# Batch 2 moved onto the seven-product path: rank products, late base builds and Pool-side x sums rescheduled

A Trainium2 kernel in raw Bass, reviewed for correctness before it was run.

## The reference

~~~python
import numpy as np
import jax
import jax.numpy as jnp
def _softmax(x, axis=-1):
    return jax.nn.softmax(x, axis=axis)
def _gelu(x):
    return jax.nn.gelu(x, approximate=True)
def _silu(x):
    return jax.nn.silu(x)
def _sigmoid(x):
    return jax.nn.sigmoid(x)
def _layernorm(x, axis=-1, eps=1e-05):
    m = jnp.mean(x, axis=axis, keepdims=True)
    v = jnp.var(x, axis=axis, keepdims=True)
    return (x - m) / jnp.sqrt(v + eps)
def _scatter_add(tgt, idx, src, axis=0):
    return tgt.at[idx].add(src)
def _segment_sum(src, seg, n):
    return jax.ops.segment_sum(src, seg, n)
kernel_name = 'mk_cond_resid_d2_seqx_r2_cde14d'
def setup_inputs(seed: int=0):
    np.random.seed(seed)
    _w = jnp.asarray
    def _rec_inputs():
        import jax
        import jax.numpy as jnp
        _rk = jax.random.key(seed)
        x = -0.0002928 + 1 * jax.random.normal(jax.random.fold_in(_rk, 1), (8, 1024, 512), jnp.float32)
        _lenS = 1024 - jax.random.randint(jax.random.fold_in(_rk, 7), (8,), 0, max(1, 1024 // 4) + 1, jnp.int32)
        _lenS2 = 1024 - jax.random.randint(jax.random.fold_in(_rk, 8), (8,), 0, max(1, 1024 // 4) + 1, jnp.int32)
        cond_1024 = -0.00356592 + 0.997978 * jax.random.normal(jax.random.fold_in(_rk, 11), (8, 512), jnp.float32)
        return (x, cond_1024)
    x, cond_1024 = _rec_inputs()
    def _L0_cond_setup():
        import jax, jax.numpy as jnp
        import numpy as np
        B, T, D = (128, 32, 512)
        ADA, INTER, RANK = (512, 512, 8)
        LN_EPS = 1e-05
        def _layernorm(x, g, b):
            mu = jnp.mean(x, axis=-1, keepdims=True)
            var = jnp.var(x, axis=-1, keepdims=True)
            return (x - mu) * jax.lax.rsqrt(var + LN_EPS) * g + b
        key = jax.random.key(seed)
        ks = jax.random.split(key, 9)
        return {'x': jax.random.normal(ks[0], (B, T, D), dtype=jnp.float32), 'ada_emb': jax.random.normal(ks[1], (B, ADA), dtype=jnp.float32), 'base_layer': jax.random.normal(ks[2], (D, D), dtype=jnp.float32), 'w1': jax.random.normal(ks[3], (ADA, INTER), dtype=jnp.float32) * 0.02, 'b1': jnp.zeros((INTER,), dtype=jnp.float32), 'w2': jax.random.normal(ks[4], (INTER, 2 * D * RANK), dtype=jnp.float32) * 0.02, 'b2': jnp.zeros((2 * D * RANK,), dtype=jnp.float32), 'ln_g': jnp.ones((ADA,), dtype=jnp.float32), 'ln_b': jnp.zeros((ADA,), dtype=jnp.float32)}
    _L0_cond_all = _L0_cond_setup()
    _L0_cond_in = {k: v for k, v in _L0_cond_all.items() if k in ('base_layer', 'w1', 'b1', 'w2', 'b2', 'ln_g', 'ln_b')}
    del _L0_cond_all
    def _L1_cond_setup():
        import jax, jax.numpy as jnp
        import numpy as np
        IN_FEATURES = 512
        OUT_FEATURES = 512
        BATCH = 32
        SEQ = 512
        EPS = 1e-08
        key = jax.random.key(seed)
        k1, k2, k3 = jax.random.split(key, 3)
        Efou = jax.random.normal(k1, (BATCH, SEQ, IN_FEATURES), dtype=jnp.float32)
        y = jax.random.normal(k2, (BATCH, IN_FEATURES), dtype=jnp.float32)
        weight = jax.random.normal(k3, (IN_FEATURES, OUT_FEATURES), dtype=jnp.float32)
        return {'Efou': Efou, 'y': y, 'weight': weight}
    _L1_cond_all = _L1_cond_setup()
    _L1_cond_in = {k: v for k, v in _L1_cond_all.items() if k in ('weight',)}
    del _L1_cond_all
    return {'x': x, 'cond_1024': cond_1024, 'L0_cond_base_layer': _L0_cond_in['base_layer'], 'L0_cond_w1': _L0_cond_in['w1'], 'L0_cond_b1': _L0_cond_in['b1'], 'L0_cond_w2': _L0_cond_in['w2'], 'L0_cond_b2': _L0_cond_in['b2'], 'L0_cond_ln_g': _L0_cond_in['ln_g'], 'L0_cond_ln_b': _L0_cond_in['ln_b'], 'L1_cond_weight': _L1_cond_in['weight']}
def reference(x, cond_1024, L0_cond_base_layer, L0_cond_w1, L0_cond_b1, L0_cond_w2, L0_cond_b2, L0_cond_ln_g, L0_cond_ln_b, L1_cond_weight):
    import jax
    import jax.numpy as jnp
    def _L0_cond_ref(x, ada_emb, base_layer, w1, b1, w2, b2, ln_g, ln_b):
        import jax, jax.numpy as jnp
        import numpy as np
        B, T, D = (128, 32, 512)
        ADA, INTER, RANK = (512, 512, 8)
        LN_EPS = 1e-05
        def _layernorm(x, g, b):
            mu = jnp.mean(x, axis=-1, keepdims=True)
            var = jnp.var(x, axis=-1, keepdims=True)
            return (x - mu) * jax.lax.rsqrt(var + LN_EPS) * g + b
        b, t, d = x.shape
        ae = _layernorm(ada_emb, ln_g, ln_b)
        h = jax.nn.gelu(ae @ w1 + b1, approximate=False)
        xw = h @ w2 + b2
        x_a, x_b = jnp.split(xw, 2, axis=-1)
        x_a = x_a.reshape(b, d, RANK)
        x_b = x_b.reshape(b, d, RANK)
        layer = base_layer[None, :, :] + jnp.einsum('bdr,bkr->bdk', x_a, x_b)
        out = jnp.einsum('btc,bco->bto', x, layer)
        return x + out
    def _L1_cond_ref(Efou, y, weight):
        import jax, jax.numpy as jnp
        import numpy as np
        IN_FEATURES = 512
        OUT_FEATURES = 512
        BATCH = 32
        SEQ = 512
        EPS = 1e-08
        scale = 1.0 / np.sqrt(np.float32(weight.shape[0]))
        ys = y * scale
        d = jax.lax.rsqrt(jnp.einsum('bi,io->bo', ys * ys, weight * weight) + EPS)
        out = jnp.einsum('bsi,io->bso', Efou * ys[:, None, :], weight) * d[:, None, :]
        return out
    x = x + _L0_cond_ref(x, cond_1024, L0_cond_base_layer, L0_cond_w1, L0_cond_b1, L0_cond_w2, L0_cond_b2, L0_cond_ln_g, L0_cond_ln_b)
    x = x + _L1_cond_ref(x, cond_1024, L1_cond_weight)
    return x
_drawn_inputs = setup_inputs
def setup_inputs(seed=0):
    import zlib
    import numpy as np
    out = dict(_drawn_inputs(seed))
    spreads = {'L0_cond_b1': (0.0, 0.465),
     'L0_cond_b2': (0.0, 0.1),
     'L0_cond_ln_g': (1.0, 0.6),
     'L0_cond_ln_b': (0.0, 0.8)}
    factors = {}
    for name, (base, spread) in spreads.items():
        noise = np.random.default_rng([zlib.crc32(name.encode()), seed]).standard_normal(out[name].shape)
        drawn = base * np.exp(spread * noise) if base else spread * noise
        out[name] = jnp.asarray(drawn.astype(out[name].dtype))
    for name, factor in factors.items():
        out[name] = (out[name] * factor).astype(out[name].dtype)
    return out
~~~

## The kernel before

This version passed the check below.

Parts that the change does not touch are left out, as marked.

~~~python
from contextlib import ExitStack
import concourse.bass as bass
from concourse import mybir
ALU = mybir.AluOpType
ACT = mybir.ActivationFunctionType
F32 = mybir.dt.float32
F32R = mybir.dt.float32r
P = 128
B = 8
T = 1024
D = 512
RANK = 8
KC = D // P
HALVES = 2
TH = T // HALVES
UNITS = 16
STORED = 5
BANKS = 4
RTMP = 2
LN_EPS = 1e-5
D_EPS = 1e-8
YS_SCALE = float(D) ** -0.5
STREAMS = 7
PAIRS = 4
RAW = 6
X_RING = 4
Q_RING = 8
FAST = (1, 3, 4, 5, 6, 7)
STEPS = (("a11", "b11", 0, True), ("a12", "b21", 2, True), ("s2", "t2", 0, False), ("s3", "t3", 2, True),
         ("s1", "t1", 0, False), ("s4", "b22", 0, False), ("a22", "t4", 2, False))
X_QUARTER = {"b11": (0, 0), "b21": (0, 1), "b12": (1, 0), "b22": (1, 1)}
X_LAST = {(0, 0): "t1", (0, 1): "t4", (1, 0): "t3", (1, 1): "b22", "sum": "t2"}
X_HOME = {"b11": (0, 0), "b21": (0, 1), "b22": (1, 1), "t1": (0, 0), "t3": (1, 0), "t4": (0, 1), "t2": "sum"}
X_LOADS = (((1, 0), (0, 0), (0, 1), (1, 1)), ((0, 0), (0, 1), (1, 0), (1, 1)))
Q_HOME = {"a11": (0, 0), "a12": (0, 1), "a22": (1, 1), "s2": (0, 0), "s3": (1, 0), "s4": (0, 1), "s1": "sum"}
ORDER = (1, 3, 0, 5, 6, 7)
NO = {b: i for i, b in enumerate(ORDER)}
FIRST = 3
PAIR = (2, 4)
PAIR_SLOT = {"b11": 0, "b21": 1, "t2": 2, "t3": 3, "t1": 4, "b22": 0, "t4": 1}
PAIR_T = ("b11", "b21", "t2", "t1", "t3", "b22", "t4")
PAIR_S = ("s1", "s3", "s2", "s4")
LATE_AT = {(3, 4): (5, 0), (3, 5): (5, 1), (3, 6): (5, 2), (4, 0): (5, 3), (4, 4): (6, 0), (4, 5): (6, 1),
           (4, 6): (6, 2), (5, 0): (6, 3), (5, 5): (7, 0), (5, 6): (7, 1), (6, 0): (7, 2), (6, 1): (7, 3)}
W2_AFTER = {(1, 2): 7, ("pair", 1): 5, ("pair", 4): 4}
W2_HOME = (0, 1, 2, 3, 4, 5, 6, 0, 1, 2, 3, 4, 0, 1, 2, 3)
def cond_residual_kernel(nc, xT, condp, w0T, w0n, w1n, wm, w2u, b2q, out):
    ctx = ExitStack()
    with ctx:
        def sb(name, shape, dt=F32):
            return ctx.enter_context(nc.sbuf_tensor(name, shape, dt))
        def sem(name):
            return ctx.enter_context(nc.semaphore(name))
        base = sb("base", [P, STORED, KC, D])
        w0s = sb("w0s", [P, 2, KC, D], F32R)
        qs = sb("qs", [P, Q_RING, 2, D], F32R)
        rs = sb("rs", [P, KC, 2, D], F32R)
        w1s = sb("w1s", [P, KC, D])
        rtmp = sb("rtmp", [P, RTMP, D])
# ... lines 60 to 84 left out
        d_row = nc.dram_tensor("d_row", (P, KC), F32).ap()
# ... lines 86 to 108 left out
        tiles = [ctx.enter_context(nc.psum_tensor(f"tile{i}", [P, D], F32)) for i in range(BANKS)]
        acc2 = ctx.enter_context(nc.psum_tensor("acc2", [P, D], F32))
        spare = ctx.enter_context(nc.psum_tensor("spare", [P, D], F32))
        aux = [ctx.enter_context(nc.psum_tensor(f"aux{i}", [P, D], F32)) for i in range(2)]
# ... lines 113 to 196 left out
        EARLY = FIRST * KC
# ... lines 198 to 270 left out
        def _(sp):
# ... lines 272 to 299 left out
            sp.dma_start(b2s, b2q).then_inc(b2_loaded, 16)
            sp.wait_ge(t_lo, len(PAIR_T))
            sp.dma_start(w0nat, w0n).then_inc(w0n_loaded, 16)
            def store_block(b, name, slot):
# ... lines 304 to 306 left out
            for b in range(B):
                quarters = X_LOADS[b not in FAST]
                if b - 2 in FAST and b - 1 in FAST:
                    store_block(b - 2, "c21", 1)
                load_x(b, *quarters[0])
                load_x(b, *quarters[1])
                if b - 1 in FAST:
                    store_block(b - 1, "c11", 0)
                elif b - 2 in FAST:
                    store_block(b - 2, "c21", 1)
                load_x(b, *quarters[2])
# ... lines 318 to 331 left out
        def _(pool):
# ... lines 333 to 344 left out
            for c in range(2):
                for g in range(2):
                    for q in range(2):
                        src = ident[:, q * 64:(q + 1) * 64].rearrange("p (r b) -> p r b", b=B)[:, :, 4 * g:4 * g + 4]
                        dst = perm[:, 2 * c + g].rearrange("p (u v r b) -> p u v r b", u=2, v=2, b=4)
                        for i in range(2):
                            at = dst[:, q, i] if c else dst[:, i, q]
                            nc.gpsimd.tensor_copy(at, src).then_inc(perm_ready, 1)
            def add_t3(b):
                raw_loaded(pool, b, (1, 0))
                nc.gpsimd.dma_start(x_raw(b, (1, 0)), xT[b, 1, 1], accum_op=ALU.add).then_inc(t3_added, 16)
            def add_t1(b):
                pool.wait_ge(x_lo, x_op[b, "b11"] + 1)
                pool.wait_ge(x_stepped, FAST.index(b) + 1)
                nc.gpsimd.dma_start(x_raw(b, (0, 0)), xT[b, 1, 0], accum_op=ALU.add).then_inc(t1_added, 16)
            def add_t4(b):
                pool.wait_ge(x_lo, x_op[b, "b21"] + 1)
                pool.wait_ge(x_stepped, FAST.index(b) + 1)
                nc.gpsimd.dma_start(x_raw(b, (0, 1)), x_raw(b, "sum"), accum_op=ALU.add).then_inc(t4_added, 16)
            def masked(b):
                if b < 4:
                    pool.wait_ge(squared, 1)
                else:
                    pool.wait_ge(squared, 2)
                if b == 2:
                    pool.wait_ge(tile_done, EARLY)
                elif b > 2:
                    pool.wait_ge(ac_done, keep(b - 2, KC - 1))
                nc.gpsimd.tensor_scalar(amk[:, b % 2], asq[:, b // 4].bitcast(F32), mask[:, 0, b % 4:b % 4 + 1], None,
                                        ALU.mult).then_inc(amk_ready, 1)
            pool.wait_ge(mask_ready, 1)
            masked(0)
            masked(1)
            masked(2)
            add_t3(1)
            masked(3)
            add_t1(1)
            add_t4(1)
            masked(4)
            add_t3(3)
            masked(5)
            add_t1(3)
            add_t4(3)
            masked(6)
            add_t3(4)
            add_t1(4)
            add_t4(4)
            add_t3(5)
            masked(7)
            add_t1(5)
            add_t4(5)
            add_t3(6)
            add_t1(6)
            add_t4(6)
            add_t3(7)
            add_t1(7)
            add_t4(7)
        @block.scalar
        def _(act):
            nc.scalar.dma_start(w0raw[:, 0], w0T[:, 0]).then_inc(w0_loaded[0], 16)
            act.wait_ge(pool_step, 1)
            nc.scalar.activation(lns[:, 15, 0:1], ones[:, 0:1], ACT.Sqrt)
            def w0_high(kc):
                act.wait_ge(w0_eyed, kc + 1)
                nc.scalar.copy(w0s[:, 0, kc], w0raw[:, kc]).then_inc(w0_hi, 1)
            def r_high(b, kc):
                act.wait_ge(r_eyed, b * KC + kc + 1)
                rs_free(act, b, kc)
# ... lines 413 to 420 left out
            w0_high(0)
            r_high(0, 0)
            w1_square(0)
            act.wait_ge(ln_step, 5)
            nc.scalar.activation(lns[:, 12, 0:B], lns[:, 2, 0:B], ACT.Sqrt).then_inc(ln_root, 1)
            w1_square(1)
            w0_high(1)
            r_high(0, 1)
            w1_square(2)
            w1_square(3)
            w0_high(2)
            r_high(0, 2)
            w0_high(3)
            r_high(0, 3)
            act.wait_ge(d2_done, 1)
            nc.scalar.copy(d2_rows, aux[1][:, 0:P]).then_inc(d2_copied, 1)
# ... lines 437 to 442 left out
            nc.scalar.dma_start(d_row, dinv[:, ORDER[0]]).then_inc(d_gathered, 16)
            r_high(1, 0)
            r_high(1, 1)
            evacuate_base(0, (0, 1))
            act.wait_ge(z_ready, 1)
            nc.scalar.activation(lns[:, 15], lns[:, 11], ACT.Gelu).then_inc(h_ready, 1)
            evacuate_base(0, (2, 3))
            r_high(1, 2)
            r_high(1, 3)
            act.wait_ge(hz_ready, 4)
            act.wait_ge(d_gathered, 16)
# ... lines 454 to 497 left out
            pair_evacuate("c", 4, 1, 1)
            def x_high(b, x):
                home = X_HOME[x] if b in FAST else x
                if b in FAST and x == "t2":
# ... lines 502 to 509 left out
            def squared_rows(to, g, bank, n):
                act.wait_ge(perm_done, n)
                nc.scalar.copy(to[:, g], bank[:]).then_inc(squared, 1)
            def q_high(b, q):
                if b == 0:
                    act.wait_ge(tile_done, EARLY - KC + q + 1)
                    src = tiles[q][:]
                elif b in FAST:
                    if Q_HOME[q] == "sum" or q[0] == "s":
                        act.wait_ge(q_stepped, 4 * FAST.index(b) + {"s1": 1, "s3": 2, "s2": 3, "s4": 4}[q])
                    elif b < STORED:
                        act.wait_ge(p_summed, keep(b, KC - 1))
                    else:
# ... lines 523 to 532 left out
                nc.scalar.copy(to, src).then_inc(p_hi, 1)
            def r_scaled_ahead(b, kc):
                act.wait_ge(r_lo, NO[b] * KC + kc + 1 - RTMP)
                nc.scalar.activation(rtmp[:, kc % RTMP], w1s[:, kc], ACT.Copy,
                                     scale=ys[:, b, kc:kc + 1]).then_inc(r_scaled, 1)
# ... lines 538 to 542 left out
            pair_evacuate("c12", 5, 0, 1)
            r_scaled_ahead(STORED, 0)
            r_scaled_ahead(STORED, 1)
            act.wait_ge(c_done, 1)
            nc.scalar.copy(c_part, aux[1][64:128, :]).then_inc(c_halved, 1)
# ... lines 548 to 552 left out
            squared_rows(csq, 1, aux[0], 4)
            x_high(0, (0, 0))
            x_high(0, (0, 1))
            for cc in range(KC):
                q_high(0, cc)
            def evacuate_out(b, h, o):
                slot = 2 * h + o // 2
                act.wait_ge(tile_done, tile_no[b, h, o])
                if o % 2 == 0 and b > 0:
                    act.wait_ge(stored[slot], 16 * b)
                nc.scalar.activation(pairs[:, slot, o % 2], tiles[o][:], ACT.Copy,
# ... lines 564 to 571 left out
                    act.wait_ge(tile_done, tile_no[b, j, m])
                    if m == 0:
                        act.wait_ge(stored[slot], 16 * b)
                    o = 2 * oh + m
                    by = dts_neg if name in ("c", "c12") else dts
                    nc.scalar.activation(pairs[:, slot, m], tiles[m][:], ACT.Copy,
                                         scale=by[:, b, o:o + 1]).then_inc(bank_free, 1)
            def keep_late(b, j):
                if (b, j) in LATE_AT:
                    n, cc = LATE_AT[b, j]
                    act.wait_ge(ac_done, keep(n, cc))
                    nc.scalar.copy(base[:, (n - 1) % STORED, cc], ranks[cc][:]).then_inc(late_kept, 1)
            def plain_batch(b):
                n = b + 1
                x_high(b, (1, 0))
                if b > 0:
                    r_high(NO[STORED], 0)
                    r_high(NO[STORED], 1)
                evacuate_out(b, 0, 0)
                x_high(b, (1, 1))
                if b > 0:
                    r_scaled_ahead(STORED, 2)
                    r_scaled_ahead(STORED, 3)
                evacuate_out(b, 0, 1)
                if b > 0:
                    r_high(NO[STORED], 2)
                    r_high(NO[STORED], 3)
                evacuate_out(b, 0, 2)
                evacuate_out(b, 0, 3)
                q_high(n, "a11")
                q_high(n, "a12")
                x_high(n, "b11")
                evacuate_out(b, 1, 0)
                x_high(n, "b21")
                evacuate_out(b, 1, 1)
                q_high(n, "s2")
                q_high(n, "s3")
                evacuate_out(b, 1, 2)
                evacuate_out(b, 1, 3)
            def store_last_quarter(b):
                act.wait_ge(bank_free, act_no[b, "c12", 1])
                nc.scalar.dma_start(out[b, 1, 0], pairs[:, 3]).then_inc(stored[3], 16)
            def fast_batch(b):
                n = b + 1
                late = n + 1 if STORED <= n < B - 1 else None
                keep_late(b - 1, 6)
                if b - 1 not in FAST:
                    x_high(b, "t2")
                    q_high(b, "s1")
                evacuate_block(b, "a", 0, 0, 0)
                x_high(b, "t3")
                q_high(b, "s4")
                q_high(b, "a22")
                keep_late(b, 0)
                if late:
                    r_high(NO[late], 0)
                    r_high(NO[late], 1)
                x_high(b, "t1")
                keep_late(b, 1)
                if late:
                    r_scaled_ahead(late, 2)
                    r_scaled_ahead(late, 3)
                if b == B - 2:
                    q_high(n, "a11")
                    q_high(n, "a12")
                x_high(b, "b22")
                evacuate_block(b, "b", 2, 1, 1)
                if late:
                    r_high(NO[late], 2)
                    r_high(NO[late], 3)
                x_high(b, "t4")
                if n not in FAST:
                    if n < B:
                        q_high(n, 0)
                        q_high(n, 1)
                    evacuate_block(b, "c", 4, 2, 1)
                    if n < B:
                        x_high(n, (0, 0))
                        q_high(n, 2)
                        q_high(n, 3)
                        x_high(n, (0, 1))
                    evacuate_block(b, "c12", 5, 3, 0)
                    store_last_quarter(b)
                    return
                if b < B - 2:
                    q_high(n, "a11")
                x_high(n, "b11")
                evacuate_block(b, "c", 4, 2, 1)
                x_high(n, "b21")
                keep_late(b, 4)
                if b < B - 2:
                    q_high(n, "a12")
                evacuate_block(b, "c12", 5, 3, 0)
                store_last_quarter(b)
                x_high(n, "t2")
                q_high(n, "s2")
                q_high(n, "s3")
                q_high(n, "s1")
                keep_late(b, 5)
                if STORED < n + 2 < B:
                    r_scaled_ahead(n + 2, 0)
                    r_scaled_ahead(n + 2, 1)
            for b in range(B):
                if b in FAST:
                    fast_batch(b)
                else:
                    plain_batch(b)
        @block.vector
        def _(dve):
            small = [0]
            def step(instruction):
                small[0] += 1
                instruction.then_inc(ln_step, 1)
                dve.wait_ge(ln_step, small[0])
            turn = [0]
            def d_next(instruction):
                turn[0] += 1
# ... lines 689 to 701 left out
            step(nc.vector.tensor_reduce(over_partitions(14), cond.rearrange("p k b -> p b k"),
                                         mybir.AxisListType.X, ALU.add))
            nc.vector.tensor_scalar(ys[:].rearrange("p b k -> p k b"), cond, YS_SCALE, None,
                                    ALU.mult).then_inc(ys_ready, 1)
            dve.wait_ge(ys_ready, 1)
# ... lines 707 to 709 left out
            dve.wait_ge(sum_done, 1)
            step(nc.vector.tensor_scalar(row(0, B), aux[0][:, 0:B], 1.0 / D, None, ALU.mult))
            step(nc.vector.tensor_tensor(by_chunk(1), cond, over_chunks(0), ALU.subtract))
            nc.vector.tensor_tensor(row(5), row(1), row(1), ALU.mult).then_inc(ln_step, 1)
# ... lines 714 to 725 left out
            def r_scale(b, kc):
                n = b * KC + kc
                slot = rtmp[:, kc % RTMP]
                if n >= RTMP:
                    dve.wait_ge(r_lo, n + 1 - RTMP)
                scaled = nc.vector.tensor_scalar(slot, w1s[:, kc], ys[:, ORDER[b], kc:kc + 1], None, ALU.mult)
                if b == 0:
                    scaled.then_inc(r_eyed, 1)
                    return
                scaled.then_inc(r_scaled, 1)
                r_eye(b, kc)
            def r_eye(b, kc):
                n = b * KC + kc
                slot = rtmp[:, kc % RTMP]
                dve.wait_ge(r_scaled, n - KC + 1)
                blk = slot[:, kc * P:(kc + 1) * P]
                nc.vector.scalar_tensor_tensor(blk, ident[:], dinv[:, ORDER[b], kc:kc + 1], blk, ALU.mult,
                                               ALU.add).then_inc(r_eyed, 1)
            def r_low(b, kc):
                dve.wait_ge(r_hi, b * KC + kc + 1)
                nc.vector.tensor_tensor(rs[:, kc, 1], rtmp[:, kc % RTMP], rs[:, kc, 0].bitcast(F32),
                                        ALU.subtract).then_inc(r_lo, 1)
            def r_build(b):
                r_scale(b, 0)
                r_scale(b, 1)
                r_low(b, 0)
                r_scale(b, 2)
                r_low(b, 1)
                r_scale(b, 3)
                r_low(b, 2)
# ... lines 756 to 816 left out
            nc.vector.tensor_reduce(mask[:, 0], sel3.rearrange("p q b -> p b q"), mybir.AxisListType.X,
                                    ALU.add).then_inc(mask_ready, 1)
            nc.vector.tensor_scalar(dts_neg[:], dts[:], -1.0, None, ALU.mult).then_inc(dts_turned, 1)
            dve.wait_ge(dts_turned, 1)
            def t_low(x):
# ... lines 822 to 877 left out
            t_low("t4")
            dve.wait_ge(t_lo, len(PAIR_T))
            r_build(2)
            pair_add("c22", 3, 4, 1, 1)
            def fix_first(cc):
                dve.wait_ge(w0n_loaded, 16)
                blk = w0nat[:, cc, cc * P:(cc + 1) * P]
# ... lines 885 to 892 left out
                nc.vector.tensor_tensor(base[:, 0, cc], base[:, 0, cc], w0nat[:, cc], ALU.add).then_inc(first_fixed, 1)
            def x_low(b, x):
                home = X_HOME[x] if b in FAST else x
                dve.wait_ge(x_hi, x_op[b, x] + 1)
# ... lines 897 to 905 left out
            def q_sums_first(b):
                if b < STORED:
                    dve.wait_ge(p_summed, keep(b, KC - 1))
                a11, a21, a22 = [q_raw(b, k) for k in ((0, 0), (1, 0), (1, 1))]
# ... lines 910 to 934 left out
            columns(dib, dinv).then_inc(cols_ready, 1)
            fix_first(0)
            dve.wait_ge(c_halved, 1)
            nc.vector.tensor_tensor(ct, aux[1][0:64, :], c_part, ALU.add).then_inc(c_step, 1)
            dve.wait_ge(c_hi, 1)
            nc.vector.tensor_tensor(csp[64:128, :], ct, csp[0:64, :].bitcast(F32), ALU.subtract).then_inc(c_lo, 1)
            fix_first(1)
            x_low(0, (0, 0))
            x_low(0, (0, 1))
            def p_sum(b, cc):
                if b == ORDER[0]:
                    dve.wait_ge(first_fixed, 3 * cc + 3)
# ... lines 947 to 950 left out
                else:
                    dve.wait_ge(bank_free, NO[b] * KC + cc + 1)
                nc.vector.tensor_tensor(base[:, b - 1, cc, :], ranks[cc][:], base[:, b - 1, cc, :],
                                        ALU.add).then_inc(p_summed, 1)
            def q_low(b, q):
                dve.wait_ge(p_hi, q_op[b, q] + 1)
                to, hi = q_slot(b, q)[:, 1], q_slot(b, q)[:, 0].bitcast(F32)
# ... lines 958 to 962 left out
                nc.vector.tensor_tensor(to, src, hi, ALU.subtract).then_inc(p_lo, 1)
            def finish_block(b, name, j, part, slot, oh):
                for m in range(2):
                    dve.wait_ge(tile_done, tile_no[b, j, m])
                    dve.wait_ge(bank_free, act_no[b, part, m])
                    to = pairs[:, slot, m]
                    o = 2 * oh + m
                    by = dts_neg if name == "c22" else dts
                    nc.vector.scalar_tensor_tensor(to, tiles[2 + m][:], by[:, b, o:o + 1], to, ALU.mult,
                                                   ALU.add).then_inc(block_out, 1)
            for cc in range(KC):
                q_low(0, cc)
            def plain_batch(b):
                n = b + 1
                x_low(b, (1, 0))
                if b > 0:
                    r_eye(NO[STORED], 0)
                    r_eye(NO[STORED], 1)
                    r_low(NO[STORED], 0)
                    r_low(NO[STORED], 1)
                x_low(b, (1, 1))
                if b == 0:
                    fix_first(2)
                    fix_first(3)
                else:
                    r_eye(NO[STORED], 2)
                    r_eye(NO[STORED], 3)
                    r_low(NO[STORED], 2)
                    r_low(NO[STORED], 3)
                for cc in range(KC):
                    p_sum(n, cc)
                q_sums_first(n)
                q_low(n, "a11")
                q_low(n, "a12")
                q_sums_last(n)
                x_low(n, "b11")
                x_low(n, "b21")
                x_sum(n)
                q_low(n, "s2")
                q_low(n, "s3")
                for cc in range(KC):
                    p_sum(n + 1, cc)
            def fast_pair(b):
                n = b + 1
                if b < B - 2:
                    if n >= STORED:
                        dve.wait_ge(late_kept, late_fast(n))
                    q_low(n, "a11")
                x_low(n, "b11")
                x_sum(n)
                if b < B - 2:
                    q_sums_first(n)
                finish_block(b, "c22", 3, "c", 2, 1)
                x_low(n, "b21")
                if b < B - 2:
                    q_low(n, "a12")
                    q_sums_last(n)
                if (b, 5) in LATE_AT:
                    x_low(n, "t2")
                    q_low(n, "s2")
                    q_low(n, "s3")
                    q_low(n, "s1")
                    finish_block(b, "c21", 6, "b", 1, 1)
                else:
                    finish_block(b, "c21", 6, "b", 1, 1)
                    x_low(n, "t2")
                    q_low(n, "s2")
                    q_low(n, "s3")
                    q_low(n, "s1")
            def fast_batch(b):
                n = b + 1
                late = n + 1 if STORED <= n < B - 1 else None
                if b - 1 not in FAST:
                    x_low(b, "t2")
                    q_low(b, "s1")
                if late:
                    r_eye(NO[late], 0)
                    r_eye(NO[late], 1)
                    r_low(NO[late], 0)
                    r_low(NO[late], 1)
                finish_block(b, "c11", 1, "a", 0, 0)
                x_low(b, "t3")
                if late:
                    r_eye(NO[late], 2)
                    r_eye(NO[late], 3)
                x_low(b, "t1")
                if late:
                    r_low(NO[late], 2)
                    r_low(NO[late], 3)
                q_low(b, "s4")
                q_low(b, "a22")
                if b == B - 2:
                    dve.wait_ge(late_kept, late_fast(n))
                    q_sums_first(n)
                    q_low(n, "a11")
                    q_low(n, "a12")
                    q_sums_last(n)
                x_low(b, "b22")
                x_low(b, "t4")
                if n in FAST:
                    fast_pair(b)
                    return
                if n < B:
                    q_low(n, 0)
                    q_low(n, 1)
                finish_block(b, "c22", 3, "c", 2, 1)
                if n < B:
                    x_low(n, (0, 0))
                    q_low(n, 2)
                    q_low(n, 3)
                    x_low(n, (0, 1))
                finish_block(b, "c21", 6, "b", 1, 1)
            for b in range(B):
                if b in FAST:
                    fast_batch(b)
                else:
                    plain_batch(b)
        @block.tensor
        def _(pe):
            pe.wait_ge(pool_step, 1)
            def warm_up(n):
                for _ in range(n):
                    nc.tensor.matmul(tiles[BANKS - 1][:, 0:P], ones[:], ones[:], start=True, stop=True)
            def narrow(at, small, wide, ready=None):
                for kc in range(KC):
                    if ready:
# ... lines 1089 to 1112 left out
            def first_base(between):
                for kc in range(KC):
                    for u, v in ((0, 0), (1, 0), (0, 1)):
                        if (u, v) == (0, 0):
                            pe.wait_ge(w0_hi, kc + 1)
                            pe.wait_ge(r_hi, kc + 1)
                        elif v:
                            pe.wait_ge(r_lo, kc + 1)
                        else:
                            pe.wait_ge(w0_lo, kc + 1)
                        for cc in range(KC):
                            last = nc.tensor.matmul(tiles[cc][:], w0s[:, u, kc, cc * P:(cc + 1) * P], rs[:, kc, v],
                                                    start=kc == 0 and (u, v) == (0, 0),
                                                    stop=kc == KC - 1 and (u, v) == (0, 1))
                            if kc == KC - 1 and v:
                                last.then_inc(tile_done, 1)
                        if kc < KC - 1 and v:
                            last.then_inc(r_used, 1)
                        between(kc, u, v)
            def base_tiles(b, between):
                for kc in range(KC):
                    pe.wait_ge(r_lo, b * KC + kc + 1)
                    for cc in range(KC):
# ... lines 1136 to 1138 left out
                        for u, v in ((0, 0), (0, 1), (1, 0)):
                            last = nc.tensor.matmul(tiles[cc][:], w0s[:, u, kc, cols], rs[:, kc, v],
                                                    start=kc == 0 and (u, v) == (0, 0),
                                                    stop=kc == KC - 1 and (u, v) == (1, 0))
                        if kc == KC - 1:
                            last.then_inc(tile_done, 1)
                        elif cc == KC - 1:
                            last.then_inc(r_used, 1)
                    between(b, kc)
            def rank_free(b, cc):
                if b > STORED:
                    pe.wait_ge(late_kept, late_fast(b - 1) - KC + cc + 1)
                elif b > 1:
                    pe.wait_ge(p_summed, keep(b - 1, cc))
                elif cc == KC - 1:
                    pe.wait_ge(first_fixed, 3 * KC)
            def rank_tile(b, cc, start=True):
                pe.wait_ge(amk_ready, b + 1)
                return nc.tensor.matmul((ranks[cc] if b else tiles[cc])[:], amk[:, b % 2, cc * P:(cc + 1) * P],
                                        csq[:, b // 4], start=start, stop=True)
            def rank(b, cc):
                rank_free(b, cc)
                rank_tile(b, cc).then_inc(ac_done, 1)
            def late_base(b, cc):
                rank_free(b, cc)
                cols = slice(cc * P, (cc + 1) * P)
                for kc in range(KC):
                    if cc == 0:
                        pe.wait_ge(r_lo, NO[b] * KC + kc + 1)
                    for u, v in ((0, 0), (0, 1), (1, 0)):
                        last = nc.tensor.matmul(ranks[cc][:], w0s[:, u, kc, cols], rs[:, kc, v],
# ... lines 1170 to 1206 left out
            def pair_product(between):
                copied = {2: 0, 4: 2, 5: 4}
                added = {3: 0, 6: 2}
                for j, (q, x, bank, opens) in enumerate(STEPS):
# ... lines 1211 to 1213 left out
                    for m in range(2):
# ... lines 1215 to 1220 left out
                        for k in range(2):
                            for u, v in ((0, 0), (0, 1), (1, 0)):
                                last = nc.tensor.matmul(tiles[bank + m][:], pair_left(q, u, k, m), pair_t(x)[:, v, k],
                                                        start=opens and k == 0 and (u, v) == (0, 0),
                                                        stop=k == 1 and (u, v) == (1, 0), skip_group_check=True)
                        last.then_inc(pair_done, 1)
                    between("pair", j)
# ... lines 1228 to 1230 left out
            def with_chain(kc):
                if kc == 0:
# ... lines 1233 to 1246 left out
                    permute(aux[0], 1, asp)
                elif kc == 1:
                    pe.wait_ge(c_lo, 1)
                    pe.wait_ge(squared, 2)
                    permute(acc2, 2, csp)
                    permute(aux[0], 3, csp)
            for kc in range(KC):
# ... lines 1254 to 1256 left out
                for cc in range(KC):
# ... lines 1258 to 1263 left out
                    for u, v in ((0, 0), (0, 1), (1, 0)):
                        last = nc.tensor.matmul(tiles[cc][:], w0s[:, u, kc, cols], rs[:, kc, v],
                                                start=kc == 0 and (u, v) == (0, 0), stop=False)
                    if kc == KC - 1:
                        rank_tile(0, cc, start=False).then_inc(tile_done, 1)
                    elif cc == KC - 1:
                        last.then_inc(r_used, 1)
                with_chain(kc)
            def bank_ready(b, j, m):
                at = j + m
                if b == 0:
                    pe.wait_ge(p_lo, at + 1)
                elif b - 1 in FAST:
                    pe.wait_ge(*((bank_free, act_no[b - 1, "c12", at]) if at < 2
                                 else (block_out, dve_no[b - 1, "c21", at - 2])))
                else:
                    pe.wait_ge(bank_free, act_no[b - 1, 1, at])
            def plain_batch(b):
                n = b + 1
                for h in range(HALVES):
                    for o in range(KC):
                        if h == 0:
                            bank_ready(b, o, 0)
                        else:
                            pe.wait_ge(bank_free, act_no[b, 0, o])
                        cols = slice(o * P, (o + 1) * P)
                        for cc in range(KC):
                            if o == 0:
                                pe.wait_ge(x_lo, x_op[b, (h, cc // 2)] + 1)
                                if h == 0:
                                    pe.wait_ge(p_lo, q_op[b, cc] + 1)
                            for u, v in ((0, 0), (0, 1), (1, 0)):
                                last = nc.tensor.matmul(tiles[o][:], q_slot(b, cc)[:, u, cols],
                                                        x_slot(b, (h, cc // 2))[:, v, cc % 2],
                                                        start=cc == 0 and (u, v) == (0, 0),
                                                        stop=cc == KC - 1 and (u, v) == (1, 0))
                        last.then_inc(tile_done, 1)
                        if h == 0:
                            rank(n, o)
                        elif h == 1:
                            rank(n + 1, o)
            given = {2: "a", 3: "c11", 4: "b", 5: "c", 6: "c22"}
            def fast_batch(b):
                n = b + 1
                for j, (q, x, bank, opens) in enumerate(STEPS):
                    pe.wait_ge(x_lo, x_op[b, x] + 1)
                    pe.wait_ge(p_lo, q_op[b, q] + 1)
                    for m in range(2):
                        if j < 2:
                            bank_ready(b, bank, m)
                        elif bank == 0:
                            pe.wait_ge(bank_free, act_no[b, given[j], m])
                        else:
                            pe.wait_ge(block_out, dve_no[b, given[j], m])
                        for k in range(2):
                            cols = slice(k * 2 * P + m * P, k * 2 * P + (m + 1) * P)
                            for u, v in ((0, 0), (0, 1), (1, 0)):
                                last = nc.tensor.matmul(tiles[bank + m][:], q_slot(b, q)[:, u, cols],
                                                        x_slot(b, x)[:, v, k],
                                                        start=opens and k == 0 and (u, v) == (0, 0),
                                                        stop=k == 1 and (u, v) == (1, 0), skip_group_check=True)
                        last.then_inc(tile_done, 1)
                    if (b, j) in LATE_AT:
                        late_base(*LATE_AT[b, j])
            for b in range(B):
                if b in FAST:
                    fast_batch(b)
                else:
                    plain_batch(b)
def kernel(**inputs):
    import numpy as np
    import concourse.bacc as bacc
    from concourse.bass_utils import run_bass_kernel_spmd
    def chunked(a):
        return np.ascontiguousarray(a.reshape(KC, P, -1).transpose(1, 0, 2))
    def columns(a):
        return np.ascontiguousarray(a.reshape(KC, P).T)
    a = {k: np.asarray(v) for k, v in inputs.items()}
# ... lines 1342 to 1359 left out
    aps = {k: nc.dram_tensor(f"in_{k}", v.shape, F32, kind="ExternalInput").ap() for k, v in arrays.items()}
    out = nc.dram_tensor("out", (B, HALVES, 2, P, 2, TH), F32, kind="ExternalOutput").ap()
# ... lines 1362 to 1365 left out
~~~

## The change

Batch 2 leaves the plain eight-tile path, so every batch after the first uses the seven-product schedule in `STEPS`. The rank products for batches 3 and 4 move into the steps of batches 1 and 2. The late base products for 5 and 6 get earlier places in `LATE_AT`, and a table `RIGHT_IN` says which batch prepares each late right operand. The Pool stream gains the three accumulating x adds for batch 2 and reorders its mask builds so that each operand is ready in time.

~~~diff
--- before.py
+++ after.py
@@ -24,9 +24,9 @@
 PAIRS = 4
 RAW = 6
 X_RING = 4
 Q_RING = 8
-FAST = (1, 3, 4, 5, 6, 7)
+FAST = tuple(range(1, B))
 STEPS = (("a11", "b11", 0, True), ("a12", "b21", 2, True), ("s2", "t2", 0, False), ("s3", "t3", 2, True),
          ("s1", "t1", 0, False), ("s4", "b22", 0, False), ("a22", "t4", 2, False))
 X_QUARTER = {"b11": (0, 0), "b21": (0, 1), "b12": (1, 0), "b22": (1, 1)}
 X_LAST = {(0, 0): "t1", (0, 1): "t4", (1, 0): "t3", (1, 1): "b22", "sum": "t2"}
@@ -39,10 +39,11 @@
 PAIR = (2, 4)
 PAIR_SLOT = {"b11": 0, "b21": 1, "t2": 2, "t3": 3, "t1": 4, "b22": 0, "t4": 1}
 PAIR_T = ("b11", "b21", "t2", "t1", "t3", "b22", "t4")
 PAIR_S = ("s1", "s3", "s2", "s4")
-LATE_AT = {(3, 4): (5, 0), (3, 5): (5, 1), (3, 6): (5, 2), (4, 0): (5, 3), (4, 4): (6, 0), (4, 5): (6, 1),
-           (4, 6): (6, 2), (5, 0): (6, 3), (5, 5): (7, 0), (5, 6): (7, 1), (6, 0): (7, 2), (6, 1): (7, 3)}
+LATE_AT = {(2, 5): (5, 0), (2, 6): (5, 1), (3, 0): (5, 2), (3, 1): (5, 3), (3, 5): (6, 0), (3, 6): (6, 1),
+           (4, 5): (6, 2), (4, 6): (6, 3), (5, 5): (7, 0), (5, 6): (7, 1), (6, 0): (7, 2), (6, 1): (7, 3)}
+RIGHT_IN = {2: 5, 3: 6, 5: 7}
 W2_AFTER = {(1, 2): 7, ("pair", 1): 5, ("pair", 4): 4}
 W2_HOME = (0, 1, 2, 3, 4, 5, 6, 0, 1, 2, 3, 4, 0, 1, 2, 3)
 def cond_residual_kernel(nc, xT, condp, w0T, w0n, w1n, wm, w2u, b2q, out):
     ctx = ExitStack()
@@ -377,21 +378,24 @@
             masked(1)
             masked(2)
             add_t3(1)
             masked(3)
+            add_t3(2)
             add_t1(1)
             add_t4(1)
             masked(4)
+            add_t1(2)
+            add_t4(2)
             add_t3(3)
             masked(5)
+            masked(6)
             add_t1(3)
             add_t4(3)
-            masked(6)
             add_t3(4)
+            masked(7)
             add_t1(4)
             add_t4(4)
             add_t3(5)
-            masked(7)
             add_t1(5)
             add_t4(5)
             add_t3(6)
             add_t1(6)
@@ -583,22 +587,12 @@
                     nc.scalar.copy(base[:, (n - 1) % STORED, cc], ranks[cc][:]).then_inc(late_kept, 1)
             def plain_batch(b):
                 n = b + 1
                 x_high(b, (1, 0))
-                if b > 0:
-                    r_high(NO[STORED], 0)
-                    r_high(NO[STORED], 1)
                 evacuate_out(b, 0, 0)
                 x_high(b, (1, 1))
-                if b > 0:
-                    r_scaled_ahead(STORED, 2)
-                    r_scaled_ahead(STORED, 3)
-                evacuate_out(b, 0, 1)
-                if b > 0:
-                    r_high(NO[STORED], 2)
-                    r_high(NO[STORED], 3)
-                evacuate_out(b, 0, 2)
-                evacuate_out(b, 0, 3)
+                for o in range(1, KC):
+                    evacuate_out(b, 0, o)
                 q_high(n, "a11")
                 q_high(n, "a12")
                 x_high(n, "b11")
                 evacuate_out(b, 1, 0)
@@ -612,9 +606,9 @@
                 act.wait_ge(bank_free, act_no[b, "c12", 1])
                 nc.scalar.dma_start(out[b, 1, 0], pairs[:, 3]).then_inc(stored[3], 16)
             def fast_batch(b):
                 n = b + 1
-                late = n + 1 if STORED <= n < B - 1 else None
+                late = RIGHT_IN.get(b)
                 keep_late(b - 1, 6)
                 if b - 1 not in FAST:
                     x_high(b, "t2")
                     q_high(b, "s1")
@@ -639,18 +633,10 @@
                 if late:
                     r_high(NO[late], 2)
                     r_high(NO[late], 3)
                 x_high(b, "t4")
-                if n not in FAST:
-                    if n < B:
-                        q_high(n, 0)
-                        q_high(n, 1)
+                if n == B:
                     evacuate_block(b, "c", 4, 2, 1)
-                    if n < B:
-                        x_high(n, (0, 0))
-                        q_high(n, 2)
-                        q_high(n, 3)
-                        x_high(n, (0, 1))
                     evacuate_block(b, "c12", 5, 3, 0)
                     store_last_quarter(b)
                     return
                 if b < B - 2:
@@ -667,11 +653,11 @@
                 q_high(n, "s2")
                 q_high(n, "s3")
                 q_high(n, "s1")
                 keep_late(b, 5)
-                if STORED < n + 2 < B:
-                    r_scaled_ahead(n + 2, 0)
-                    r_scaled_ahead(n + 2, 1)
+                if n in RIGHT_IN and b > 1:
+                    r_scaled_ahead(RIGHT_IN[n], 0)
+                    r_scaled_ahead(RIGHT_IN[n], 1)
             for b in range(B):
                 if b in FAST:
                     fast_batch(b)
                 else:
@@ -974,22 +960,11 @@
                 q_low(0, cc)
             def plain_batch(b):
                 n = b + 1
                 x_low(b, (1, 0))
-                if b > 0:
-                    r_eye(NO[STORED], 0)
-                    r_eye(NO[STORED], 1)
-                    r_low(NO[STORED], 0)
-                    r_low(NO[STORED], 1)
                 x_low(b, (1, 1))
-                if b == 0:
-                    fix_first(2)
-                    fix_first(3)
-                else:
-                    r_eye(NO[STORED], 2)
-                    r_eye(NO[STORED], 3)
-                    r_low(NO[STORED], 2)
-                    r_low(NO[STORED], 3)
+                fix_first(2)
+                fix_first(3)
                 for cc in range(KC):
                     p_sum(n, cc)
                 q_sums_first(n)
                 q_low(n, "a11")
@@ -1030,12 +1005,15 @@
                     q_low(n, "s3")
                     q_low(n, "s1")
             def fast_batch(b):
                 n = b + 1
-                late = n + 1 if STORED <= n < B - 1 else None
+                late = RIGHT_IN.get(b)
                 if b - 1 not in FAST:
                     x_low(b, "t2")
                     q_low(b, "s1")
+                if b == 2:
+                    for cc in range(KC):
+                        p_sum(3, cc)
                 if late:
                     r_eye(NO[late], 0)
                     r_eye(NO[late], 1)
                     r_low(NO[late], 0)
@@ -1050,28 +1028,23 @@
                     r_low(NO[late], 2)
                     r_low(NO[late], 3)
                 q_low(b, "s4")
                 q_low(b, "a22")
+                if b == 2:
+                    for cc in range(KC):
+                        p_sum(4, cc)
                 if b == B - 2:
                     dve.wait_ge(late_kept, late_fast(n))
                     q_sums_first(n)
                     q_low(n, "a11")
                     q_low(n, "a12")
                     q_sums_last(n)
                 x_low(b, "b22")
                 x_low(b, "t4")
-                if n in FAST:
+                if n < B:
                     fast_pair(b)
                     return
-                if n < B:
-                    q_low(n, 0)
-                    q_low(n, 1)
                 finish_block(b, "c22", 3, "c", 2, 1)
-                if n < B:
-                    x_low(n, (0, 0))
-                    q_low(n, 2)
-                    q_low(n, 3)
-                    x_low(n, (0, 1))
                 finish_block(b, "c21", 6, "b", 1, 1)
             for b in range(B):
                 if b in FAST:
                     fast_batch(b)
@@ -1297,12 +1270,9 @@
                                                         x_slot(b, (h, cc // 2))[:, v, cc % 2],
                                                         start=cc == 0 and (u, v) == (0, 0),
                                                         stop=cc == KC - 1 and (u, v) == (1, 0))
                         last.then_inc(tile_done, 1)
-                        if h == 0:
-                            rank(n, o)
-                        elif h == 1:
-                            rank(n + 1, o)
+                        rank(h + 1, o)
             given = {2: "a", 3: "c11", 4: "b", 5: "c", 6: "c22"}
             def fast_batch(b):
                 n = b + 1
                 for j, (q, x, bank, opens) in enumerate(STEPS):
@@ -1322,8 +1292,12 @@
                                                         x_slot(b, x)[:, v, k],
                                                         start=opens and k == 0 and (u, v) == (0, 0),
                                                         stop=k == 1 and (u, v) == (1, 0), skip_group_check=True)
                         last.then_inc(tile_done, 1)
+                    if b == 1 and j >= len(STEPS) - KC:
+                        rank(3, j - len(STEPS) + KC)
+                    elif b == 2 and j < KC:
+                        rank(4, j)
                     if (b, j) in LATE_AT:
                         late_base(*LATE_AT[b, j])
             for b in range(B):
                 if b in FAST:
~~~

## The check

The check is the build for the chip, then a run in the instruction-level simulator with its race detector on. The run must end, and the outputs must be finite and agree with the reference within bounds. The ways it can end:

A. it passes
B. a data race: two accesses to the same memory (SBUF, PSUM or DRAM) that nothing orders, a PSUM bank conflict among them
C. a semaphore race: a wait that different increments can meet, or an increment or clear that is not ordered with a wait and can change what the wait sees
D. deadlock or hang: instructions wait on each other for ever, whether the build finds the cycle, the simulator stops, or the run times out
E. NaN or inf turns up in an output or on the way
F. wrong values: finite, but they differ from the reference by more than the check allows
G. a read of memory that was never written or still holds another tile's data, or an access out of bounds
H. the build refuses the kernel: no space, an operand or instruction that the hardware rules do not allow, or a check of the builder such as low-precision accumulation
I. the chip stops the program with an error

## The review, before the run

The hidden tables (`x_op`, `q_op`, `tile_no`, `act_no`, `dve_no`, raw slots) are assumed to follow `FAST`. Plain-to-fast and fast-to-fast transitions both existed before.

**Rank products, safe.** `rank(3, cc)` runs after steps 3 to 6 of batch 1. It waits for `p_summed` 5 to 8, which `p_sum(2)` supplies at the end of plain batch 0. `rank(4, cc)` runs after steps 0 to 3 of batch 2 and waits for 9 to 12, from `p_sum(3)` at the top of DVE's batch 2. `p_sum(4)` waits for PE step 3. That step needs only `t3` and `c11` from DVE's batch 2, and both precede it. There is no cycle, and each rank bank is read before its next write.

**Masks, safe.** `masked(5)`, `masked(6)` and `masked(7)` wait for `ac_done` 12, 16 and 20. These are reached at (1,6), (2,3) and (3,1). Their consumers are at (2,5), (3,5) and (5,5). Each `amk` half is overwritten only after its last matmul.

**Late bases, safe.** Every `LATE_AT` step is 0, 1, 5 or 6, and ACT has a `keep_late` call for each. `late_kept` reaches 4 at (3,1), before batch 5's operands are split in ACT's batch 4. It reaches 8 through `keep_late(4, 6)`, before batch 6's `a11`. Slots 0 and 1 are rewritten long after batches 1 and 2.

**Right operands, safe.** `r_scaled_ahead(6, 0)` needs `r_lo` 15, which batch 2 supplies. `r_eye(4, 0)` needs `r_scaled` 13, which is that same scaling. Reuse of `rs` for batch 6 needs the last batch-5 product at (3,1), and that step does not depend on the blocked DVE code. Batch 7 follows the same pattern in batches 4 and 5.

**x and q rings, safe.** With four x slots, (2,`t2`) is operation 13 and replaces 9, which is (1,`b22`). With eight q slots, (2,`s1`) is 15 and replaces (1,`s3`). Both were consumed earlier.

**Pool adds, the place to trust least.** Until now each batch ran `add_t3`, `add_t1`, `add_t4` before the next batch's `add_t3`. `add_t1(b)` waits for `x_stepped`. `x_sum(b)` raises it after reading the finished `t3`, which should mean a wait on `t3_added`. So two `add_t3` transfers were never in flight together. The new stream is:

`add_t3(1)`, `masked(3)`, `add_t3(2)`, `add_t1(1)`.

Nothing between the two adds waits for `t3_added`. `masked(3)` waits for `squared` and `ac_done` 4, reached in the first half of batch 0. `add_t3(2)` then waits only for its raw quarter. With six raw slots, four are used by batch 0 and five by batch 1. Batch 2's first quarter is item 9 and replaces item 3, the last quarter of batch 0, so its load should need only `x_lo` 4.

DVE runs `x_sum(1)` much later, after `p_sum(1)`, the q sums and `x_low(1, "b21")`. If the load also queues behind batch 0's stores, ACT's evacuations still do not wait for `x_sum(1)`.

Both DMAs do `.then_inc(t3_added, 16)`. The wait for 16 behind `x_sum(1)` can therefore be met by part of each. The Trainium skill, "DMA: Bandwidth & Descriptors", says that DMAs are not ordered by sharing a queue and that two in flight on one semaphore can satisfy an early wait. In practice the first add probably lands well before, so values would likely be right, but no wait proves it. A detector that treats Pool's queue as first-in first-out would accept the order.

The other adds are ordered. `add_t1(2)` and `add_t4(2)` wait on batch-2 `x_lo` values that follow ACT's batch-1 `t1` and `t4`. `add_t3(3)` follows `x_stepped` 2.

**Deadlock from that order.** The load for `add_t3(2)` does not depend on `add_t1(1)`, so Pool should not block itself.

**Numerics and layout.** Batch 2 gets the same arithmetic as its neighbours. The host unpacking cannot be seen here.

A 31%, B 7%, C 50%, D 6%, E 1%, F 3%, G 1%, H 1%, I 0%

Forecast: C

## The result

The version failed with a semaphore race.

~~~text
SemaphoreRace: DVE (I-1348) waits for semaphore $186 t3_added >= 16, which can be met by Pool (I-244) (incremented it to 16) and also by Pool (I-249) (incremented it to 32): on hardware the wait may pass after either.
~~~

## The repair

A later version passed the same check. Against the failing version:

~~~diff
--- before.py
+++ after.py
@@ -19,19 +19,19 @@
 RTMP = 2
 LN_EPS = 1e-5
 D_EPS = 1e-8
 YS_SCALE = float(D) ** -0.5
 STREAMS = 7
 PAIRS = 4
 RAW = 6
 X_RING = 4
 Q_RING = 8
-FAST = tuple(range(1, B))
+FAST = (1, 2, 3, 4, 5, 6, 7)
 STEPS = (("a11", "b11", 0, True), ("a12", "b21", 2, True), ("s2", "t2", 0, False), ("s3", "t3", 2, True),
          ("s1", "t1", 0, False), ("s4", "b22", 0, False), ("a22", "t4", 2, False))
 X_QUARTER = {"b11": (0, 0), "b21": (0, 1), "b12": (1, 0), "b22": (1, 1)}
 X_LAST = {(0, 0): "t1", (0, 1): "t4", (1, 0): "t3", (1, 1): "b22", "sum": "t2"}
 X_HOME = {"b11": (0, 0), "b21": (0, 1), "b22": (1, 1), "t1": (0, 0), "t3": (1, 0), "t4": (0, 1), "t2": "sum"}
 X_LOADS = (((1, 0), (0, 0), (0, 1), (1, 1)), ((0, 0), (0, 1), (1, 0), (1, 1)))
 Q_HOME = {"a11": (0, 0), "a12": (0, 1), "a22": (1, 1), "s2": (0, 0), "s3": (1, 0), "s4": (0, 1), "s1": "sum"}
 ORDER = (1, 3, 0, 5, 6, 7)
 NO = {b: i for i, b in enumerate(ORDER)}
@@ -373,21 +373,21 @@
                     pool.wait_ge(ac_done, keep(b - 2, KC - 1))
                 nc.gpsimd.tensor_scalar(amk[:, b % 2], asq[:, b // 4].bitcast(F32), mask[:, 0, b % 4:b % 4 + 1], None,
                                         ALU.mult).then_inc(amk_ready, 1)
             pool.wait_ge(mask_ready, 1)
             masked(0)
             masked(1)
             masked(2)
             add_t3(1)
             masked(3)
-            add_t3(2)
             add_t1(1)
             add_t4(1)
+            add_t3(2)
             masked(4)
             add_t1(2)
             add_t4(2)
             add_t3(3)
             masked(5)
             masked(6)
             add_t1(3)
             add_t4(3)
             add_t3(4)
~~~

## Which parts matter

Each of these was run through the same check:

- only the part of the repair at lines 28 to 28 (from `FAST = tuple(range(1, B))`) of the failing version: failed with a semaphore race, as before
- only the part of the repair at lines 382 to 385 (from `add_t3(2)`) of the failing version: passed the check

## Why

Every `add_t3(b)` starts an accumulating DMA ending in `.then_inc(t3_added, 16)`. The single semaphore `t3_added` serves all batches, so a batch's wait is told apart only by the running total. In the printed Pool stream the first call is `add_t3(1)`, which brings the total to 16. The second in the failing version is `add_t3(2)`, which brings it to 32. These are the two Pool increments in the message, I-244 and I-249. The wait for 16 on DVE is meant for the first of them.

For that wait to mean only the first add, the second must not start until the first has landed, for example until DVE has passed the wait. The old Pool order gave this:

- `add_t3(1)`, `masked(3)`, `add_t1(1)`, `add_t4(1)`, `masked(4)`, `add_t3(3)`.

`add_t1(1)` holds Pool at `pool.wait_ge(x_stepped, FAST.index(b) + 1)`, which is a wait for 1. The next `add_t3` came after it in Pool's program order.

The change put the new call ahead of that wait:

- `add_t3(1)`, `masked(3)`, `add_t3(2)`, `add_t1(1)`, `add_t4(1)`.

Between the two adds stands only `masked(3)`, which waits on `squared` and `ac_done`. `add_t3(2)` itself waits through `raw_loaded` for its x quarter. The check shows that none of these waits puts DVE's wait before the second add. The second DMA could therefore be in flight while DVE was still waiting for 16. Nothing made Pool wait for the first DMA to finish, and program order on Pool did not count as an order between the two completions. That is the reported race.

The repair moves `add_t3(2)` behind `add_t1(1)` and `add_t4(1)`. Pool now passes batch 1's waits on `x_lo` and `x_stepped` before it issues the second add. Later batches already had this form. Each `add_t1(b)` and `add_t4(b)` pair stands between `add_t3(b)` and the next `add_t3`; only the pair (1, 2) broke the rule.

The runs decide which part matters. The move at lines 382 to 385 alone passed. The respelling of `FAST` alone failed as before. With `B = 8`, `tuple(range(1, B))` already holds the same seven values as the literal, so that line has nothing to do with the fault. Since the move alone passed, the rest of the change also passes: the new `LATE_AT`, `RIGHT_IN`, the moved `rank` and `p_sum` calls, and the other mask and add moves.

The move is a cure and does not merely silence the check. It leaves the wait and the increments as they were and adds a real order, because Pool must first pass batch 1's waits on `x_lo` and `x_stepped` before it issues the second transfer, and the check accepts that order. A separate semaphore for each add that may be in flight would be another remedy; this was not run.

The evidence does not settle the exact DVE line of the wait, nor where `x_stepped` and `x_lo` are incremented, since those lines are left out. That the order runs through `x_stepped` is the most natural reading of the printed waits. How close in time the two adds came is not shown either.

## On a chip

It could do harm: if the two adds overlap, 16 can be reached by part of each, and DVE could read an incompletely summed `t3` for batch 1, giving finite wrong values with no error. This rests on the Trainium skill, "DMA: Bandwidth & Descriptors", which says that a DMA's sixteen increments come from engines finishing independently and that two transfers in flight on one semaphore can meet an early wait. Whether they would overlap here is not shown, since `masked(3)` first waits for rank products issued during batch 0, which may leave the first add time to land.

## The review in hindsight

The review was right in letter and cause. The deciding step was to write out the new Pool stream and ask what stands between the two adds: "Nothing between the two adds waits for `t3_added`." It then noted that both DMAs increment the same semaphore and that "The wait for 16 behind `x_sum(1)` can therefore be met by part of each." The tool's message names two Pool increments of `t3_added`, to 16 and to 32, and says that either can meet the wait for 16. The comparison with the old alternation of `add_t3`, `add_t1`, `add_t4` also points straight at the repair.

One hedge was weak: "A detector that treats Pool's queue as first-in first-out would accept the order." The page cited just before it says that sharing a queue does not order two DMAs' completions, so a detector that follows the page would not accept it, and the hedge was a weak ground for expecting a pass.

The places called safe (rank products, masks, late bases, right operands, rings) are borne out: the version with only the Pool move passed with all of them unchanged.

## What to carry to other kernels

When a change inserts another DMA into a stream that counts completions on one shared semaphore, list that semaphore's increments in issue order. Between each neighbouring pair, where some wait is for the first alone and not for the total of both, find the wait proving that the first has landed, such as one that shows its consumer has already passed. A call moved ahead of the wait that used to separate two transfers loses that order even though the issuing engine and the totals stay the same. Program order on the issuing engine is no substitute. Remedies to consider are issuing the second transfer after a signal that follows the consumer's wait, and giving each transfer in flight its own semaphore, which the Trainium skill advises.
